# A change to a kernel

A Trainium2 kernel in raw Bass. Each change is traced through the code before it is run; then its result is given, and at the end why.

## The inputs

From the reference program:

~~~python
kernel_name = 'mk_sandwich_d2_jaxref_r8_c45b1c'
~~~

The reference program's inputs, by name, type and shape:

~~~text
L0_attn_X: float32 [2, 1024, 256]
L0_attn_Wq: float32 [256, 256]
L0_attn_bq: float32 [256]
L0_attn_Wk: float32 [256, 256]
L0_attn_bk: float32 [256]
L0_attn_Wv: float32 [256, 256]
L0_attn_bv: float32 [256]
L0_attn_Wo: float32 [256, 256]
L0_attn_bo: float32 [256]
L0_ffn_w_gate: int8 [256, 1024]
L0_ffn_w_up: int8 [256, 1024]
L0_ffn_w_down: int8 [1024, 256]
L0_ffn_s_gate: float32 [1024]
L0_ffn_s_up: float32 [1024]
L0_ffn_s_down: float32 [256]
L1_attn_W: float32 [256, 768]
L1_attn_b: float32 [768]
L1_ffn_w1: float32 [1024, 256]
L1_ffn_b1: float32 [1024]
L1_ffn_w2: float32 [256, 1024]
L1_ffn_b2: float32 [256]
~~~

## The kernel

This version passes the check below. Parts that the changes do not touch are left out, as marked.

~~~python
from contextlib import ExitStack
import numpy as np
from concourse import mybir
F32 = mybir.dt.float32
F16 = mybir.dt.float16
BF16 = mybir.dt.bfloat16
I8 = mybir.dt.int8
ALU = mybir.AluOpType
ACT = mybir.ActivationFunctionType
AX_X = mybir.AxisListType.X
P = 128
HEADS = 16
QUAD = 4
BANK = 512
EPS = 1e-5
QUANT_EPS = 1e-8
XS = 16.0
WS = 64.0
QS = 16.0
FS = 1.0 / 16.0
BIG = 3.0e38
TWICE_QQ = float(np.array([QS * QS] * 2, np.float16).view(np.float32)[0])
class Tally:
    def __init__(self, sem, step=1):
        self.sem, self.step, self.count, self.value = sem, step, 0, {}
    def mark(self, *key):
        self.count += self.step
        self.value[key] = self.count
def sandwich(nc, x_in, wq, wk, wv, wo, bqk, bv, bo, wg, wu, wd, sg, su, sd, w2, b2qkv, w1t, b1, w2t, b2, out):
    B, S, D = x_in.shape
    TOK = B * S
    NT = TOK // P
    CH = BANK
    TC = CH // P
    NC = TOK // CH
    CB = S // CH
    KC = D // P
    DH = D // HEADS
    INTER = 4 * wg.shape[1]
    FB = INTER // P
    NQ = HEADS // QUAD
    NQUADS = B * NQ
    KT = S // P
    NST = 3
    assert D == KC * P and DH * 8 == P and QUAD * 32 == P and CB == 2 and NC == 4
    whole = ExitStack()
    with whole:
        def sem(name):
            return whole.enter_context(nc.semaphore(name))
        def sb(stack, name, shape, dt):
            return stack.enter_context(nc.sbuf_tensor(name, shape, dt))
        def pb(stack, name, shape, dt):
            return stack.enter_context(nc.psum_tensor(name, shape, dt))
# ... lines 54 to 61 left out
        wu16 = sb(whole, "wu16", [P, KC, INTER], F16)
# ... lines 63 to 77 left out
        t32 = y[:].rearrange("p i d -> p (i d)").rearrange("p (a c) -> p a c", a=2)
# ... lines 79 to 84 left out
        scratch = nc.dram_tensor("qk_scratch", [HEADS, 4 * DH, TOK], F16, kind="Internal")
        den_scr = nc.dram_tensor("den_scratch", [NQUADS, QUAD, S], F32, kind="Internal")
        rec_scr = nc.dram_tensor("rec_scratch", [NQUADS, QUAD, S], F32, kind="Internal")
# ... lines 88 to 108 left out
        def then(engine, name, instruction):
            steps[name] += 1
            instruction.then_inc(step_sem[name], 1)
            engine.wait_ge(step_sem[name], steps[name])
        def ln_rows(dve, mv, stats, tiles):
            for i, t in enumerate(tiles):
                last = nc.vector.bn_stats(stats[:, i, :], t)
            then(dve, "dve", last)
            for i in range(len(tiles)):
                last = nc.vector.bn_aggr(mv[:, i, :], stats[:, i, :])
            return last
        life = ExitStack()
        VW = DH + 1
        assert (NQUADS - 1) % NST == 1
        LOADS = (((0, slice(0, 2 * DH)), (2 * DH, slice(0, DH))),
                 ((0, slice(2 * DH, 3 * DH)), (DH, slice(2 * DH, 4 * DH))))
        QK_ROWS, ROWS = 3 * DH, 3 * DH + 2
        HALF = P // 2
# ... lines 127 to 139 left out
        ps = pb(whole, "ps", [P, 8, BANK], F32)
# ... lines 141 to 156 left out
        xt_lo0 = sb(ph, "xt_lo0", [P, 2, KC, CH], F16)
        qk16 = sb(ph, "qk16", [P, 2, 4, KC, CH], F16)
        ps_t = ps[:, 0:KC, :]
        ps_v = ps[:, 2, :].rearrange("p (i d) -> p i d", i=2)
        ps_q = (ps[:, 3, :], ps[:, 7, :])
        ps_w = ps[:, 7, 0:2]
        stats_done = sem("p0_stats_done")
        rstd_done = sem("p0_rstd_done")
# ... lines 165 to 167 left out
        xt_lo_done = sem("p0_xt_lo_done")
        w0_hi_done = sem("w0_hi_done")
        w0_done = sem("w0_done")
        qk_made = sem("qk_made")
        qk_t32 = sem("qk_t32")
        qk_hi = sem("qk_hi")
        qk_lo = sem("qk_lo")
        v_made = sem("v_made")
        v_done = sem("v_done")
        wsum_done = sem("wsum_done")
        scales_made = sem("scales_made")
# ... lines 179 to 193 left out
        KINDS = [([(t, 0, 4)], (slice(t, t + 1), slice(0, 4))) for t in range(TC, KT)]
# ... lines 195 to 197 left out
        DIAGONAL = len(KINDS) - 2
        PAIRS = [(pair, kind) for pair in range(2) for kind in range(len(KINDS))]
        MAXES = 2 * len(PAIRS)
        assert sum(n for k in KINDS for _, _, n in k[0]) == KT * (KT + 1) // 2
        UNITS = [(c, j) for c in range(CB) for j in range(TC * (c + 1))]
        NU = len(UNITS)
        DIAGS = [u for u, (c, j) in enumerate(UNITS) if j >= TC * c]
        JOBS = [("q", 2, 3), ("v", 2, 1), ("q", 3, 0), ("q", 3, 1), ("v", 3, 0), ("q", 3, 2), ("q", 3, 3), ("v", 3, 1)]
        PIECES_AT = {job: (4 * n + 4, 4 * n + 6) for n, job in enumerate(JOBS)}
        PLAN = ((0, 2, 2), (0, 2, 0), (0, 2, 0), (0, 2, 0), (0, 2, 2), (0, 2, 2),
                (0, 2, 2), (0, 2, 2), (0, 2, 2), (0, 2, 0), (0, 2, 0), (0, 2, 0))
        assert sum(map(sum, PLAN)) == MAXES
        def pieces_by(n, slot):
            i, u = divmod(n, NU)
            return (i + 1) * MAXES + LEAD + sum(map(sum, PLAN[:u])) + sum(PLAN[u][:slot])
        LEAD = 8
        LAG = 2
# ... lines 215 to 233 left out
        def width(u):
            c, j = UNITS[u]
            first = max(CH * c, P * j)
            return first, CH * (c + 1) - first
        def max_slot(i, n):
            return (i * (MAXES + 1) + n) % 3
# ... lines 240 to 242 left out
        NH, NA = 6, 4
# ... lines 244 to 258 left out
        ORDER = []
        for word in (
                "WO:0.0 WO:0.1 WO:0.2 WO:0.3 STAT0:0 ADD0:0 LNS1:0 LNN1:0 TURN1:0 LOW1:0 WO:1.0 GU:0.0 WO:1.1 GU:0.1 "
                "WO:1.2 WO:1.3 GU:0.2 RECIP:7 STAT0:1 GU:0.3 GU:0.4 ADD0:1 NORM:7 GU:0.5 LNS1:1 GU:0.6 GU:0.7 TURN1:1 "
                "WO:2.0 WO:2.1 LNN1:1 WO:2.2 LOW1:1 GU:1.0 WO:2.3 GU:1.1 DOWN1:0.0 STAT0:2 GU:1.2 DOWN1:0.1 DOWN1:0.2 "
                "DOWN1:0.3 ADD0:2 GU:1.3 LNS1:2 STAT1:0 WO:3.0 GU:1.4 WO:3.1 WO:3.2 LNN1:2 WO:3.3 ADD1:0 TURN1:2 GU:1.5 "
                "STAT0:3 GU:1.6 LOW1:2 GU:1.7 GU:2.0 GU:2.1 GU:2.2 ADD0:3 GU:2.3 DOWN1:1.0 GU:2.4 DOWN1:1.1 LNS1:3 GU:2.5 "
# ... lines 266 to 278 left out
        LAST = NU * (NQUADS - 1)
        EARLY_TILE = {LAST + u: i for i, u in enumerate((0, 1, 2, 3))}
        EARLY_TURN = LAST + 10
        FIRST, LATE = ORDER[:TC + 6], ORDER[TC + 6:]
        assert FIRST[0][0] == "WO" and FIRST[-2][0] == "TURN1"
        SLOTTED = ("WO", "TURN1", "DOWN1", "TURN2", "BACK", "TURN3", "DOWN3")
        TILED = ("WO", "DOWN1", "DOWN3")
# ... lines 286 to 288 left out
        NPAIR = {"GU": FB, "QKV": 3, "UP": FB // 2}
        BLOCKED = [s for s in ORDER if s[0] in NPAIR]
        pair_use = {s: n for n, s in enumerate(BLOCKED)}
        def numbered(*kinds):
            return {s: n for n, s in enumerate(s for s in ORDER if s[0].rstrip("0123") in kinds)}
        outs, lns, turns = numbered("STAT"), numbered("LNN"), numbered("TURN")
        adds = {("STAT" + s[0][-1], *s[1:]): n + 1 for s, n in numbered("ADD").items()}
        def part_of(s):
            return slice(0, TC) if len(s) == 2 else slice(TC // 2 * s[2], TC // 2 * (s[2] + 1))
        HIDDEN = [(s[0], s[1], f) for s in BLOCKED if s[0] != "QKV"
# ... lines 299 to 301 left out
        BEFORE = {"LNS1": "STAT0", "LNS2": "STAT1", "LNS3": "STAT2", "GU": "TURN1", "QKV": "TURN2", "UP": "TURN3",
# ... lines 303 to 328 left out
        GATED = with_lag("GU", 1)
        HIGH = with_lag("GU", 1) | with_lag("UP", 2)
        LOW = with_lag("GU", 4) | with_lag("UP", 2)
        xn_turned = [filled[t] for t in turns]
        def high_half(engine, m):
            n = hiddens[HIDDEN[m][0:2]]
            engine.wait_ge(h32_done, m + 1)
            if n >= 2 and HIDDEN[m][2] == 0:
                engine.wait_ge(slot_made, down_made[n - 2])
            src, dst = h32[:, m % NH, :], h_hi[:, n % 2, HIDDEN[m][2], :]
            if HIDDEN[m][0] == "GU":
                nc.scalar.activation(dst, src, ACT.Copy).then_inc(hi_done, 1)
            else:
                nc.vector.tensor_copy(dst, src).then_inc(hi_done, 1)
# ... lines 343 to 372 left out
        def slot_index(n):
            return 0 if n < 2 else n % 2
        def slot_of(s):
            return ps_slot[slot_index(slot_use[s[0:2]])]
        def pair_of(key):
            return ps_blk[pair_use[key] % 2]
        with nc.Block() as block:
            @block.sync
            def _(sp):
                def stacks(i, *which):
                    b, g = i // NQ, i % NQ
                    m = g * QUAD * DH // P
                    if i % NQ == m * P // (QUAD * DH):
                        for c in range(CB * b, CB * (b + 1)):
                            sp.wait_ge(qk_stored[c][m], 16 * 4)
                    if i >= NST:
                        sp.wait_ge(scores_made, 2 * NU * (i - NST + 1))
                    if i < NST:
                        sp.wait_ge(stack_rows, i + 1)
                    rows = scratch[g * QUAD:(g + 1) * QUAD, :, b * S:(b + 1) * S].rearrange("(p f) r t -> f r p t", f=2)
                    for w in which:
                        for r, part in LOADS[w]:
                            for f in range(2):
                                at, n = f * HALF + r, part.stop - part.start
                                sp.dma_start((q_st, k_st)[w][i % NST][at:at + n], rows[f, part])\
                                    .then_inc(stacks_in[i % NST], 16)
                def max_rows(i):
                    sp.wait_ge(max_split, i + 1)
                    for r in range(2):
                        sp.dma_start(q_st[i % NST][QK_ROWS + r:P:HALF].rearrange("f p (t n) -> f (p t) n", n=P),
                                     max_hl[:, i % 2, r, :]).then_inc(max_rows_in[i % 2], 16)
                def store_den(i):
                    sp.wait_ge(o_copied, CB * (i + 1))
                    sp.dma_start(den_scr[i], o_sb[DH:P:32, i % 2, :]).then_inc(den_out, 16)
                def load_den(i):
                    sp.wait_ge(den_out, 16 * (i + 1))
                    sp.dma_start(den[:, i % 2, :], den_scr[i].rearrange("h (a b) -> (h a) b", b=32)).then_inc(den_in, 16)
                def spread_den(i):
                    sp.wait_ge(rec_done, i + 1)
                    sp.dma_start(rec_scr[i].rearrange("h (a b) -> (h a) b", b=32), den[:, i % 2, :]).then_inc(rec_out, 16)
                    sp.wait_ge(rec_out, 16 * (i + 1))
                    if i >= 2:
                        sp.wait_ge(attn_done, i - 1)
                    for h in range(QUAD):
                        sp.dma_start(rec_b[32 * h:32 * h + 32, i % 2, :],
                                     rec_scr[i, h, :].partition_broadcast(32)).then_inc(rec_in[i % 2], 16)
                def gather(i):
                    sp.wait_ge(attn_done, i + 1)
                    b, g = divmod(i, NQ)
                    for h in range(QUAD):
                        k, row = divmod((QUAD * g + h) * DH, P)
                        sp.dma_start(attn[row:row + DH, k, b * S:(b + 1) * S], o_sb[32 * h:32 * h + DH, i % 2, :])\
                            .then_inc(attn_in[i % 2], 16)
                def load_x(c):
                    src = x_in.rearrange("b (n p) d -> p (b n) d", p=P)[:, TC * c:TC * (c + 1), :]
                    sp.dma_start(x[:, TC * c:TC * (c + 1), :], src).then_inc(x_loaded[c], 16)
                def store_qk(c, blocks):
                    for u in blocks:
                        m = u // 2
                        heads = scratch[m * P // DH:(m + 1) * P // DH, :, c * CH:(c + 1) * CH]
                        for a, made in ((2 * (u % 2), qk_hi), (2 * (u % 2) + 1, qk_lo)):
                            sp.wait_ge(made, 4 * c + u + 1)
                            sp.dma_start(heads[:, a * DH:(a + 1) * DH, :], qk16[:, c % 2, a, m, :]).then_inc(qk_stored[c][m], 16)
                for c in range(NC):
                    load_x(c)
# ... lines 438 to 441 left out
                for dst, src in ((sg_sb, sg), (su_sb, su), (b1_sb, b1), (bl_sb, b2qkv)):
                    sp.dma_start(dst[:], src).then_inc(small_loaded, 16)
                for dst, src in ((sd_b, sd), (b2_b, b2)):
                    sp.dma_start(dst[:], src.partition_broadcast(P)).then_inc(small_loaded, 16)
                sp.dma_start(wo_sb[:], wo.rearrange("(k p) n -> p k n", p=P)).then_inc(wo_loaded, 16)
                sp.dma_start(bo_b[:], bo.partition_broadcast(P)).then_inc(small_loaded, 16)
                sp.wait_ge(w0_done, 1)
                for n, w in enumerate((wg, wu, wd)):
                    sp.dma_start(i8_words[:, n, :].rearrange("p (k n) -> p k n", n=w.shape[1]),
                                 w.rearrange("(k p) n -> p k n", p=P)).then_inc(i8_loaded, 16)
                store_qk(0, range(4))
                store_qk(1, range(2))
                stacks(0, 0, 1)
                store_qk(1, range(2, 4))
                stacks(1, 0, 1)
                store_qk(2, range(4))
                stacks(2, 0, 1)
                store_qk(3, range(4))
                max_rows(0)
                for i in range(NQUADS):
# ... lines 462 to 489 left out
            def _(pe):
                def take_slot(s):
                    n = slot_use[s[0:2]]
                    if n == 0:
                        pe.wait_ge(max_split, NQUADS)
                    elif n == 3:
                        pe.wait_ge(o_copied, CB * NQUADS)
                    else:
                        pe.wait_ge(*freed[used[n - 1 if n <= 2 else n - 2]])
                    return slot_of(s)
                def take_pair(key):
                    if pair_use[key] >= 2:
                        pe.wait_ge(*pair_freed[pair_use[key] - 2])
                    elif pair_use[key] == 0:
                        pe.wait_ge(exp_done, 2 * NU * NQUADS)
                    return pair_of(key)
                def blocks(s, halves):
                    par = turns[(BEFORE[s[0]], s[1])] % 2
                    ps = take_pair(s)
                    for i, (terms, col) in enumerate(halves):
                        cols = slice(col * P, (col + 1) * P)
                        jobs = [(w, r, k) for k in range(KC) for w, r in terms]
                        for j, (w, r, k) in enumerate(jobs):
                            last = nc.tensor.matmul(ps[:, i, :], w[:, k, cols], r[:, par, k, :],
                                                    start=j == 0, stop=j == len(jobs) - 1)
                    last.then_inc(pair_made, 1)
                def project(s):
                    c, i = s[1:3]
                    if i == 0:
# ... lines 519 to 521 left out
                        for arrived in attn_in:
                            pe.wait_ge(arrived, 16 * QUAD * (NQ // 2) * (c // CB + 1))
                        take_slot(s)
                    rows = slice((TC * c + i) * P, (TC * c + i + 1) * P)
# ... lines 526 to 580 left out
                def masks(out, half):
                    rows = slice(half * HALF, (half + 1) * HALF)
                    at = half * HALF
                    lower, upper = out[:], out.rearrange("p (b n) -> p b n", n=P)[:, :, HALF:]
                    return ((lower, pick[rows, HALF:HALF + P], behind[rows, :, at:at + P]),
                            (upper, pick[rows, 0:P], behind[rows, :, at:at + HALF]))
# ... lines 587 to 619 left out
                def turn_max(i):
                    pe.wait_ge(max_full, i + 1)
                    nc.tensor.transpose(ps_m[0:QUAD * KT, max_slot(i, MAXES), 0:P],
                                        rowmax[:, i % 2].rearrange("p h t -> p (h t)"), ident[:]).then_inc(max_turned, 1)
                def scores(i, u, pair):
                    c, j = UNITS[u]
                    first, w = width(u)
                    if u == 0 and pair == 0:
                        pe.wait_ge(max_rows_in[i % 2], 32 * (i // 2 + 1))
                        if i == 0:
                            pe.wait_ge(xt_lo_done, NC)
                            pe.wait_ge(qk_t32, 4 * NC)
                            pe.wait_ge(v_done, 2 * NC)
                    n = 2 * (i * NU + u) + pair
                    if n >= 2:
# ... lines 635 to 640 left out
                def product(i, u):
# ... lines 642 to 648 left out
                    if u in DIAGS:
                        pe.wait_ge(masked, i * len(DIAGS) + DIAGS.index(u) + 1)
                    if j == 0 and i * CB + c >= 1:
                        pe.wait_ge(o_copied, i * CB + c)
                    at = first - CH * c
                    tile = (i // NQ) * KT + j
# ... lines 655 to 660 left out
                issued = [0]
                def pieces(stop):
                    start, stop = issued[0], min(stop, NQUADS * MAXES)
                    issued[0] = max(start, stop)
                    for m in range(start, stop, 2):
                        i, k = divmod(m, MAXES)
                        piece_pair(i, k)
                        if k == 0 and i:
                            turn_max(i - 1)
                    if start < NQUADS * MAXES <= stop:
                        turn_max(NQUADS - 1)
                def turn(c):
                    pe.wait_ge(xn_done, c + 1)
                    pe.wait_ge(consts, 3)
                    if c >= 1:
                        pe.wait_ge(xt_lo_done, c)
                    for i in range(TC):
                        for k in range(KC):
                            last = nc.tensor.transpose(ps_t[:, k, i * P:(i + 1) * P], xn[:, c % 2, i, k * P:(k + 1) * P],
                                                       ident[:])
                    last.then_inc(turned, 1)
                def make_qk(c, u, between=0):
                    n = 4 * c + u
                    if u == 0:
                        pe.wait_ge(w0_done, 1)
                        pe.wait_ge(xt_lo_done, c + 1)
                    if n >= 2:
                        pe.wait_ge(qk_t32, n - 1)
                    hi, lo = xt_hi0[:, c % 2], xt_lo0[:, c % 2]
                    cols = slice(D * (u % 2) + (u // 2) * P, D * (u % 2) + (u // 2 + 1) * P)
                    terms = [(w, r, k) for k in range(KC) for w, r in ((w0_hi, hi), (w0_hi, lo), (w0_lo, hi))]
                    for j, (w, r, k) in enumerate(terms):
                        if 2 * j == len(terms):
                            pieces(between)
                        last = nc.tensor.matmul(ps_q[u % 2], w[:, k, cols], r[:, k, :], start=j == 0, stop=j == len(terms) - 1)
                    last.then_inc(qk_made, 1)
                def make_v(c, half, between=0):
                    if 2 * c + half:
                        pe.wait_ge(v_done, 2 * c + half)
                    hi, lo = xt_hi0[:, c % 2], xt_lo0[:, c % 2]
                    for i in range(2):
                        if i:
                            pieces(between)
                        rows = slice((2 * half + i) * P, (2 * half + i + 1) * P)
                        terms = [(r, w, k) for k in range(KC) for r, w in ((hi, w0_hi), (hi, w0_lo), (lo, w0_hi))]
                        for j, (r, w, k) in enumerate(terms):
                            last = nc.tensor.matmul(ps_v[:, i, :], r[:, k, rows], w[:, k, 2 * D:3 * D],
                                                    start=j == 0, stop=j == len(terms) - 1)
                    last.then_inc(v_made, 1)
                turn(0)
                for c in range(CB + 1):
                    for u in range(4 if c < CB else 3):
                        make_qk(c, u)
                        if u == 0:
                            turn(c + 1)
                        if u % 2:
                            make_v(c, u // 2)
                pieces(2)
                for kind, c, n in JOBS:
                    between, behind_it = PIECES_AT[kind, c, n]
                    if kind == "q":
                        make_qk(c, n, between)
                    else:
                        make_v(c, n, between)
                    pieces(behind_it)
                pieces(pieces_by(0, 0))
                pe.wait_ge(act_step, 2)
                pe.wait_ge(qk_t32, 4 * NC)
                nc.tensor.matmul(ps_w, ones[:], wsum[:], start=True, stop=True).then_inc(wsum_all, 1)
                for n in range(NQUADS * NU):
                    i, u = divmod(n, NU)
# ... lines 732 to 746 left out
            def _(act):
                sc = 1.0 / (XS * WS)
                def stage(s):
# ... lines 750 to 774 left out
                    elif kind == "QKV" and s[2] < 2:
                        f = s[2]
                        act.wait_ge(pair_made, pair_use[s] + 1)
                        for i in range(2):
# ... lines 779 to 782 left out
                            else:
                                if c >= 1:
                                    act.wait_ge(kv_done, 2 * (c - 1) + i + 1)
                                nc.scalar.activation(kt32[:, i, :], src, ACT.Identity, bias=bias, scale=sc).then_inc(k_done, 1)
                            if 4 * c + 2 * f + i:
                                act.wait_ge(q_done, 4 * c + 2 * f + i)
# ... lines 789 to 793 left out
                def copy_out(n):
                    i, c = divmod(n, CB)
                    act.wait_ge(pv_done, i * NU + (TC if c == 0 else NU))
                    if i >= 2 and c == 0:
                        act.wait_ge(attn_in[i % 2], 16 * QUAD * (i // 2))
                    nc.scalar.activation(o_sb[:, i % 2, c * CH:(c + 1) * CH], ps_o, ACT.Copy).then_inc(o_copied, 1)
# ... lines 800 to 805 left out
                def high(c):
                    act.wait_ge(turned, c + 1)
                    if c >= 2:
                        act.wait_ge(v_made, 2 * (c - 1))
                        act.wait_ge(qk_made, 4 * (c - 1))
                    nc.scalar.activation(xt_hi0[:, c % 2], ps_t, ACT.Copy).then_inc(xt_hi_done, 1)
                def weight_sum(i):
                    act.wait_ge(tern_loaded, 32)
                    then(act, "act", nc.scalar.activation(below[:], w12f[:, i, :], ACT.Abs, accum_out=wsum[:, i:i + 1]))
                def widen(n, dst):
                    act.wait_ge(i8_loaded, 48)
                    nc.scalar.activation(dst[:].rearrange("p a b -> p (a b)"), i8[:, n, :], ACT.Copy).then_inc(i8_cast, 1)
                high(0)
                act.wait_ge(bq_done, 1)
                for c in range(NC):
                    for u in range(4):
                        n, a, m = 4 * c + u, u % 2, u // 2
                        act.wait_ge(qk_made, n + 1)
                        if n >= 2:
                            act.wait_ge(qk_lo, n - 1)
                        nc.scalar.activation(t32[:, n % 2, :], ps_q[u % 2], ACT.Identity,
                                             bias=bqk16[:, 2 * a + m:2 * a + m + 1], scale=QS / (XS * WS)).then_inc(qk_t32, 1)
                        act.wait_ge(qk_t32, n + 1)
                        if c >= 2:
                            act.wait_ge(qk_stored[c - 2][m], 16 * 4)
                        nc.scalar.activation(qk16[:, c % 2, 2 * a, m, :], t32[:, n % 2, :], ACT.Copy).then_inc(qk_hi, 1)
                        if u == 0 and c + 1 < NC:
                            high(c + 1)
                        if (c, u) == (2, 2):
                            weight_sum(0)
                        elif (c, u) == (2, 3):
                            weight_sum(1)
                        elif (c, u) == (3, 0):
                            act.wait_ge(wl_loaded, 16)
                            nc.scalar.activation(wl_hi[:], wlf[:], ACT.Copy, scale=WS).then_inc(wl_hi_done, 1)
                        elif (c, u) == (3, 1):
                            widen(0, wg16)
                        elif (c, u) == (3, 2):
                            widen(1, wu16)
                widen(2, wd16)
                act.wait_ge(wsum_all, 1)
                nc.scalar.activation(thr[:, 0, :], ps_w, ACT.Copy, scale=1.0 / (D * INTER)).then_inc(wsum_done, 1)
# ... lines 848 to 870 left out
            def _(pool):
                def rstd(var, dst, scale, done):
                    then(pool, "pool", nc.gpsimd.tensor_scalar(dst, var, EPS, None, ALU.add))
                    last = nc.gpsimd.tensor_tensor(dst, dst, minus_half[:, 0:dst.shape[1]], ALU.pow)
                    if scale != 1.0:
                        then(pool, "pool", last)
                        last = nc.gpsimd.tensor_scalar(dst, dst, scale, None, ALU.mult)
                    last.then_inc(done, 1)
                def stage(s):
# ... lines 880 to 894 left out
                    elif kind == "FACTOR":
                        b = c
                        pool.wait_ge(q_done, 4 * CB * (b + 1))
                        pool.wait_ge(kv_done, 2 * CB * (b + 1))
                        t = tot[:, b]
                        then(pool, "pool", nc.gpsimd.tensor_tensor(t, sums[:, :, :, CB * b], sums[:, :, :, CB * b + 1], ALU.add))
# ... lines 901 to 904 left out
                    for m in LOW.get(s, ()):
# ... lines 906 to 909 left out
                        nc.gpsimd.tensor_tensor(h_lo[:, n % 2, f, :], h32[:, m % NH, :], h_hi[:, n % 2, f, :],
                                                ALU.subtract).then_inc(lo_done, 1)
                def normalise(i):
                    pool.wait_ge(rec_in[i % 2], 16 * QUAD * (i // 2 + 1))
                    pool.wait_ge(o_copied, CB * (i + 1))
                    nc.gpsimd.tensor_tensor(o_sb[:, i % 2, :], o_sb[:, i % 2, :], rec_b[:, i % 2, :], ALU.mult).then_inc(attn_done, 1)
                then(pool, "pool", nc.gpsimd.memset(ident[:], 0.0))
# ... lines 917 to 928 left out
                def rstd_of(c):
                    pool.wait_ge(stats_done, c + 1)
                    if c >= 2:
                        pool.wait_ge(xn_done, c - 1)
                    r = rstd0[:, c % 2, :]
                    then(pool, "pool", nc.gpsimd.tensor_scalar(r, mv0[:, c % 2, :, 1], EPS, None, ALU.add))
                    then(pool, "pool", nc.gpsimd.tensor_tensor(r, r, minus_half[:, 0:TC], ALU.pow))
                    nc.gpsimd.tensor_scalar(r, r, XS, None, ALU.mult).then_inc(rstd_done, 1)
# ... lines 937 to 944 left out
                for half in range(2):
                    rows = slice(half * HALF, (half + 1) * HALF)
                    nc.gpsimd.tensor_copy(pick[rows, HALF:P], ident[rows, rows]).then_inc(masks_made, 1)
                    pool.wait_ge(masks_made, 3 + half)
                nc.gpsimd.memset(v_aug[:, :, 0:HEADS * VW].rearrange("p n (h e) -> p n h e", e=VW)[:, :, :, DH], 1.0).then_inc(v_ones, 1)
                nc.gpsimd.memset(v_aug[:, :, HEADS * VW:], 1.0).then_inc(v_ones, 1)
                def bias_parts(n, b):
                    rest = below[:, 0:4 * D].bitcast(F32).rearrange("p (n d) -> p n d", n=2)
                    then(pool, "pool", nc.gpsimd.tensor_copy(bias3[:, n, :], b[:]))
                    then(pool, "pool", nc.gpsimd.tensor_tensor(rest[:, n, :], b[:], bias3[:, n, :], ALU.subtract))
                    then(pool, "pool", nc.gpsimd.tensor_copy(bias3[32:64, n, :], rest[32:64, n, :]))
                    then(pool, "pool", nc.gpsimd.tensor_copy(bias3[64:96, n, :], rest[64:96, n, :]))
                    then(pool, "pool", nc.gpsimd.tensor_tensor(rest[64:96, n, :], rest[64:96, n, :], bias3[64:96, n, :],
                                                               ALU.subtract))
                    nc.gpsimd.tensor_copy(bias3[64:96, n, :], rest[64:96, n, :]).then_inc(bias_made, 1)
                    pool.wait_ge(bias_made, n + 1)
                for c in range(2, NC):
                    rstd_of(c)
                for c in range(NC):
                    for u in range(4):
                        n, a, m = 4 * c + u, u % 2, u // 2
                        pool.wait_ge(qk_hi, n + 1)
                        if c >= 2:
                            pool.wait_ge(qk_stored[c - 2][m], 16 * 4)
# ... lines 969 to 1002 left out
            def _(dve):
                def stage(s):
# ... lines 1005 to 1008 left out
                    elif kind.startswith("STAT"):
# ... lines 1010 to 1018 left out
                        if outs[s]:
                            dve.wait_ge(owed_done, min(outs[s], 3 * NC))
                        src = src[:, part]
                        if kind == "STAT1":
                            row = sd_b[:].unsqueeze(1).broadcast_to([P, TC, D])
                            nc.vector.tensor_tensor(y[:], src, row, ALU.mult).then_inc(slot_free, 1)
                            dve.wait_ge(*freed[source])
                            src = y
# ... lines 1027 to 1099 left out
                    if kind in ("UP", "DOWN3"):
                        for m in HIGH.get(s, ()):
                            high_half(dve, m)
                def maxima(i, n):
                    pair, kind = PAIRS[n // 2]
                    h, (blocks, (tiles, slots)) = 2 * (n % 2) + pair, KINDS[kind]
                    dve.wait_ge(max_made, i * MAXES + n + 1)
                    if i == 0 and n == 0:
                        dve.wait_ge(masks_made, 1)
                    dst = parts[:, i % 2, h, tiles, slots]
                    src = ps_m[:, max_slot(i, n), :].rearrange("p (a b k) -> p a b k", a=dst.shape[1], b=dst.shape[2])
                    nc.vector.tensor_reduce(dst, src, axis=AX_X, op=ALU.max).then_inc(max_read, 1)
                def finish_max(i):
                    dve.wait_ge(max_read, MAXES * (i + 1))
                    nc.vector.tensor_reduce(rowmax[:, i % 2], parts[:, i % 2], axis=AX_X, op=ALU.max).then_inc(max_full, 1)
                def split_max(i):
                    dve.wait_ge(max_turned, i + 1)
                    if i >= 2:
                        dve.wait_ge(max_rows_in[i % 2], 32 * (i // 2))
                    src = ps_m[0:QUAD * KT, max_slot(i, MAXES), 0:P]
                    hi, lo = max_hl[:, i % 2, 0, :], max_hl[:, i % 2, 1, :]
                    then(dve, "dve", nc.vector.tensor_scalar(hi, src, -1.0 / (QS * QS), None, ALU.mult))
                    nc.vector.scalar_tensor_tensor(lo, src, -1.0 / (QS * QS), hi, ALU.mult, ALU.subtract).then_inc(max_split, 1)
                def reciprocals(i):
                    dve.wait_ge(den_in, 16 * (i + 1))
                    nc.vector.reciprocal(den[:, i % 2, :], den[:, i % 2, :]).then_inc(rec_done, 1)
                def ternary(n):
                    if n == 0:
                        dve.wait_ge(tern_loaded, 32)
                        dve.wait_ge(thr_made, 1)
                        dve.wait_ge(act_step, 2)
                        dve.wait_ge(bias_made, 2)
                    then(dve, "dve", nc.vector.tensor_scalar(below[:], w12f[:, n, :], thr[:, 1, n:n + 1], None, ALU.is_lt))
                    then(dve, "dve", nc.vector.scalar_tensor_tensor(
                        (w1_16, w2_16)[n][:].rearrange("p a b -> p (a b)"), w12f[:, n, :], thr[:, 0, n:n + 1], below[:],
                        ALU.is_gt, ALU.subtract))
                def ln(c):
                    dve.wait_ge(x_loaded[c], 16)
                    if c >= 2:
                        dve.wait_ge(rstd_done, c - 1)
                        dve.wait_ge(stats_done, c)
                    ln_rows(dve, mv0[:, c % 2], stats0, [x[:, TC * c + i, :] for i in range(TC)]).then_inc(stats_done, 1)
                def normalise(c):
                    dve.wait_ge(rstd_done, c + 1)
                    dve.wait_ge(stats_done, c + 1)
                    if c >= 2:
                        dve.wait_ge(turned, c - 1)
                    for i in range(TC):
                        last = nc.vector.tensor_scalar(xn[:, c % 2, i, :], x[:, TC * c + i, :], mv0[:, c % 2, i, 0:1],
                                                       rstd0[:, c % 2, i:i + 1], ALU.subtract, ALU.mult)
                    last.then_inc(xn_done, 1)
                def low(c):
                    dve.wait_ge(xt_hi_done, c + 1)
                    if c >= 2:
                        dve.wait_ge(v_made, 2 * (c - 1))
                        dve.wait_ge(qk_made, 4 * (c - 1))
                    nc.vector.tensor_tensor(xt_lo0[:, c % 2], ps_t, xt_hi0[:, c % 2], ALU.subtract).then_inc(xt_lo_done, 1)
                def copy_v(c, half):
                    dve.wait_ge(v_made, 2 * c + half + 1)
                    if c == 0:
                        dve.wait_ge(bqk_loaded, 32)
                    for i in range(2):
                        last = nc.vector.scalar_tensor_tensor(
                            v_aug[:, TC * c + 2 * half + i, 0:HEADS * VW].rearrange("p (h e) -> p h e", e=VW)[:, :, 0:DH],
                            ps_v[:, i, :].rearrange("p (h d) -> p h d", d=DH),
                            1.0 / (XS * WS), bv_b[:].rearrange("p (h d) -> p h d", d=DH), ALU.mult, ALU.add)
                    last.then_inc(v_done, 1)
                ln(0)
                normalise(0)
# ... lines 1169 to 1177 left out
                for c in range(2, NC):
                    ln(c)
                begun = 0
                for c in range(NC):
                    if c + 1 < NC:
                        low(c + 1)
                    for half in range(2):
                        if ("v", c, half) in PIECES_AT:
                            upto = PIECES_AT["v", c, half][0]
                            for n in range(begun, upto):
                                maxima(0, n)
                            begun = upto
                        copy_v(c, half)
                        if half == 0 and c + 2 < NC:
                            normalise(c + 2)
                for i in range(NQUADS):
                    for n in range(begun if i == 0 else 0, MAXES):
                        maxima(i, n)
# ... lines 1196 to 1209 left out
def kernel(**inputs):
# ... lines 1211 to 1215 left out
    def columns(v):
        return np.ascontiguousarray(v.reshape(-1, 128).T)
    def words(v):
        return np.ascontiguousarray(v).view(np.int32)
# ... lines 1220 to 1231 left out
    for name, v in arrays.items():
        v = np.ascontiguousarray(v)
        fed[f"in_{name}"] = v
        args.append(nc.dram_tensor(f"in_{name}", list(v.shape), mb.dt.from_np(v.dtype), kind="ExternalInput").ap())
    shape = a["L0_attn_X"].shape
    out = nc.dram_tensor("out_x", list(shape), mb.dt.float32, kind="ExternalOutput").ap()
# ... lines 1238 to 1240 left out
~~~

## The check

Each version is built for the chip and then run in the instruction-level simulator with its race detector on. The run must end, and the outputs must be finite and agree with the reference within bounds. A version can fail by a data race, a semaphore race, a deadlock, NaN or inf, wrong values, a read of memory that it has not written, or a refusal by the build. The simulator fills memory that was never written with NaN and refuses most reads of bytes that still belong to an earlier tile.

## Change 1, to the kernel above

~~~diff
--- before.py
+++ after.py
@@ -157,8 +157,7 @@
         xt_lo0 = sb(ph, "xt_lo0", [P, 2, KC, CH], F16)
         qk16 = sb(ph, "qk16", [P, 2, 4, KC, CH], F16)
         ps_t = ps[:, 0:KC, :]
-        ps_v = ps[:, 2, :].rearrange("p (i d) -> p i d", i=2)
-        ps_q = (ps[:, 3, :], ps[:, 7, :])
+        ps_job = (ps[:, 2, :], ps[:, 7, :])
         ps_w = ps[:, 7, 0:2]
         stats_done = sem("p0_stats_done")
         rstd_done = sem("p0_rstd_done")
@@ -168,11 +167,10 @@
         xt_lo_done = sem("p0_xt_lo_done")
         w0_hi_done = sem("w0_hi_done")
         w0_done = sem("w0_done")
-        qk_made = sem("qk_made")
+        job_made = sem("job_made")
         qk_t32 = sem("qk_t32")
         qk_hi = sem("qk_hi")
         qk_lo = sem("qk_lo")
-        v_made = sem("v_made")
         v_done = sem("v_done")
         wsum_done = sem("wsum_done")
         scales_made = sem("scales_made")
@@ -202,8 +200,23 @@
         UNITS = [(c, j) for c in range(CB) for j in range(TC * (c + 1))]
         NU = len(UNITS)
         DIAGS = [u for u, (c, j) in enumerate(UNITS) if j >= TC * c]
-        JOBS = [("q", 2, 3), ("v", 2, 1), ("q", 3, 0), ("q", 3, 1), ("v", 3, 0), ("q", 3, 2), ("q", 3, 3), ("v", 3, 1)]
-        PIECES_AT = {job: (4 * n + 4, 4 * n + 6) for n, job in enumerate(JOBS)}
+        STEPS = []
+        for word in ("T0 q0.0 T1 q0.1 q1.0 q1.1 v0.0 v0.1 q0.2 q0.3 T2 v1.0 "
+                     "v1.1 q1.2 q1.3 T3 q2.0 v2.0 q2.1 q2.2 q2.3 v2.1 q3.0 v3.0 q3.1 q3.2 q3.3 v3.1").split():
+            STEPS.append((word[0], *(int(n) for n in word[1:].split("."))))
+        JOBS = [step for step in STEPS if step[0] != "T"]
+        job = {step: n for n, step in enumerate(JOBS)}
+        q_use = {step[1:]: n for n, step in enumerate(step for step in JOBS if step[0] == "q")}
+        v_use = {step[1:]: n for n, step in enumerate(step for step in JOBS if step[0] == "v")}
+        last_of = [max(n for step, n in job.items() if step[1] == c) for c in range(NC)]
+        BEGIN = job["v", 1, 0]
+        PAIRS_AT = {}
+        for n in range(BEGIN + 1, len(JOBS)):
+            at = 2 * (n - BEGIN - 1)
+            PAIRS_AT[JOBS[n]] = tuple(1 + (len(PAIRS) - 1) * (at + h) // (2 * (len(JOBS) - BEGIN - 1)) for h in (1, 2))
+        assert PAIRS_AT[JOBS[-1]][1] == len(PAIRS)
+        def bank_of(step):
+            return ps_job[job[step] % 2]
         PLAN = ((0, 2, 2), (0, 2, 0), (0, 2, 0), (0, 2, 0), (0, 2, 2), (0, 2, 2),
                 (0, 2, 2), (0, 2, 2), (0, 2, 2), (0, 2, 0), (0, 2, 0), (0, 2, 0))
         assert sum(map(sum, PLAN)) == MAXES
@@ -431,7 +444,7 @@
                         m = u // 2
                         heads = scratch[m * P // DH:(m + 1) * P // DH, :, c * CH:(c + 1) * CH]
                         for a, made in ((2 * (u % 2), qk_hi), (2 * (u % 2) + 1, qk_lo)):
-                            sp.wait_ge(made, 4 * c + u + 1)
+                            sp.wait_ge(made, q_use[c, u] + 1)
                             sp.dma_start(heads[:, a * DH:(a + 1) * DH, :], qk16[:, c % 2, a, m, :]).then_inc(qk_stored[c][m], 16)
                 for c in range(NC):
                     load_x(c)
@@ -449,13 +462,14 @@
                 for n, w in enumerate((wg, wu, wd)):
                     sp.dma_start(i8_words[:, n, :].rearrange("p (k n) -> p k n", n=w.shape[1]),
                                  w.rearrange("(k p) n -> p k n", p=P)).then_inc(i8_loaded, 16)
-                store_qk(0, range(4))
+                store_qk(0, range(2))
                 store_qk(1, range(2))
                 stacks(0, 0, 1)
+                stacks(1, 0, 1)
+                store_qk(0, range(2, 4))
                 store_qk(1, range(2, 4))
-                stacks(1, 0, 1)
+                stacks(2, 0, 1)
                 store_qk(2, range(4))
-                stacks(2, 0, 1)
                 store_qk(3, range(4))
                 max_rows(0)
                 for i in range(NQUADS):
@@ -679,24 +693,31 @@
                             last = nc.tensor.transpose(ps_t[:, k, i * P:(i + 1) * P], xn[:, c % 2, i, k * P:(k + 1) * P],
                                                        ident[:])
                     last.then_inc(turned, 1)
-                def make_qk(c, u, between=0):
-                    n = 4 * c + u
-                    if u == 0:
+                def take_bank(step):
+                    if job[step] < 2:
                         pe.wait_ge(w0_done, 1)
-                        pe.wait_ge(xt_lo_done, c + 1)
-                    if n >= 2:
-                        pe.wait_ge(qk_t32, n - 1)
+                    else:
+                        freed_by = JOBS[job[step] - 2]
+                        if freed_by[0] == "q":
+                            pe.wait_ge(qk_t32, q_use[freed_by[1:]] + 1)
+                        else:
+                            pe.wait_ge(v_done, v_use[freed_by[1:]] + 1)
+                    pe.wait_ge(xt_lo_done, step[1] + 1)
+                    return bank_of(step)
+                def make_qk(step, between):
+                    c, u = step[1:]
+                    to = take_bank(step)
                     hi, lo = xt_hi0[:, c % 2], xt_lo0[:, c % 2]
                     cols = slice(D * (u % 2) + (u // 2) * P, D * (u % 2) + (u // 2 + 1) * P)
                     terms = [(w, r, k) for k in range(KC) for w, r in ((w0_hi, hi), (w0_hi, lo), (w0_lo, hi))]
                     for j, (w, r, k) in enumerate(terms):
                         if 2 * j == len(terms):
                             pieces(between)
-                        last = nc.tensor.matmul(ps_q[u % 2], w[:, k, cols], r[:, k, :], start=j == 0, stop=j == len(terms) - 1)
-                    last.then_inc(qk_made, 1)
-                def make_v(c, half, between=0):
-                    if 2 * c + half:
-                        pe.wait_ge(v_done, 2 * c + half)
+                        last = nc.tensor.matmul(to, w[:, k, cols], r[:, k, :], start=j == 0, stop=j == len(terms) - 1)
+                    last.then_inc(job_made, 1)
+                def make_v(step, between):
+                    c, half = step[1:]
+                    to = take_bank(step).rearrange("p (i d) -> p i d", i=2)
                     hi, lo = xt_hi0[:, c % 2], xt_lo0[:, c % 2]
                     for i in range(2):
                         if i:
@@ -704,25 +725,22 @@
                         rows = slice((2 * half + i) * P, (2 * half + i + 1) * P)
                         terms = [(r, w, k) for k in range(KC) for r, w in ((hi, w0_hi), (hi, w0_lo), (lo, w0_hi))]
                         for j, (r, w, k) in enumerate(terms):
-                            last = nc.tensor.matmul(ps_v[:, i, :], r[:, k, rows], w[:, k, 2 * D:3 * D],
+                            last = nc.tensor.matmul(to[:, i, :], r[:, k, rows], w[:, k, 2 * D:3 * D],
                                                     start=j == 0, stop=j == len(terms) - 1)
-                    last.then_inc(v_made, 1)
-                turn(0)
-                for c in range(CB + 1):
-                    for u in range(4 if c < CB else 3):
-                        make_qk(c, u)
-                        if u == 0:
-                            turn(c + 1)
-                        if u % 2:
-                            make_v(c, u // 2)
-                pieces(2)
-                for kind, c, n in JOBS:
-                    between, behind_it = PIECES_AT[kind, c, n]
-                    if kind == "q":
-                        make_qk(c, n, between)
+                    last.then_inc(job_made, 1)
+                PIECES = 2
+                for step in STEPS:
+                    between, behind_it = (PIECES * n for n in PAIRS_AT.get(step, (0, 0)))
+                    if step[0] == "T":
+                        turn(step[1])
+                    elif step[0] == "q":
+                        make_qk(step, between)
                     else:
-                        make_v(c, n, between)
-                    pieces(behind_it)
+                        make_v(step, between)
+                    if step == JOBS[BEGIN]:
+                        pieces(PIECES)
+                    else:
+                        pieces(behind_it)
                 pieces(pieces_by(0, 0))
                 pe.wait_ge(act_step, 2)
                 pe.wait_ge(qk_t32, 4 * NC)
@@ -806,8 +824,7 @@
                 def high(c):
                     act.wait_ge(turned, c + 1)
                     if c >= 2:
-                        act.wait_ge(v_made, 2 * (c - 1))
-                        act.wait_ge(qk_made, 4 * (c - 1))
+                        act.wait_ge(job_made, last_of[c - 2] + 1)
                     nc.scalar.activation(xt_hi0[:, c % 2], ps_t, ACT.Copy).then_inc(xt_hi_done, 1)
                 def weight_sum(i):
                     act.wait_ge(tern_loaded, 32)
@@ -817,31 +834,31 @@
                     nc.scalar.activation(dst[:].rearrange("p a b -> p (a b)"), i8[:, n, :], ACT.Copy).then_inc(i8_cast, 1)
                 high(0)
                 act.wait_ge(bq_done, 1)
-                for c in range(NC):
-                    for u in range(4):
-                        n, a, m = 4 * c + u, u % 2, u // 2
-                        act.wait_ge(qk_made, n + 1)
+                for kind, *at in STEPS:
+                    if kind == "T" and at[0]:
+                        high(at[0])
+                    elif kind == "q":
+                        c, u = at
+                        n, a, m = q_use[c, u], u % 2, u // 2
+                        act.wait_ge(job_made, job[kind, c, u] + 1)
                         if n >= 2:
                             act.wait_ge(qk_lo, n - 1)
-                        nc.scalar.activation(t32[:, n % 2, :], ps_q[u % 2], ACT.Identity,
+                        nc.scalar.activation(t32[:, n % 2, :], bank_of(("q", c, u)), ACT.Identity,
                                              bias=bqk16[:, 2 * a + m:2 * a + m + 1], scale=QS / (XS * WS)).then_inc(qk_t32, 1)
                         act.wait_ge(qk_t32, n + 1)
                         if c >= 2:
                             act.wait_ge(qk_stored[c - 2][m], 16 * 4)
                         nc.scalar.activation(qk16[:, c % 2, 2 * a, m, :], t32[:, n % 2, :], ACT.Copy).then_inc(qk_hi, 1)
-                        if u == 0 and c + 1 < NC:
-                            high(c + 1)
-                        if (c, u) == (2, 2):
+                        if (c, u) == (2, 1):
                             weight_sum(0)
                         elif (c, u) == (2, 3):
                             weight_sum(1)
                         elif (c, u) == (3, 0):
                             act.wait_ge(wl_loaded, 16)
                             nc.scalar.activation(wl_hi[:], wlf[:], ACT.Copy, scale=WS).then_inc(wl_hi_done, 1)
-                        elif (c, u) == (3, 1):
+                        elif (c, u) == (3, 2):
                             widen(0, wg16)
-                        elif (c, u) == (3, 2):
-                            widen(1, wu16)
+                widen(1, wu16)
                 widen(2, wd16)
                 act.wait_ge(wsum_all, 1)
                 nc.scalar.activation(thr[:, 0, :], ps_w, ACT.Copy, scale=1.0 / (D * INTER)).then_inc(wsum_done, 1)
@@ -960,9 +977,10 @@
                     pool.wait_ge(bias_made, n + 1)
                 for c in range(2, NC):
                     rstd_of(c)
-                for c in range(NC):
-                    for u in range(4):
-                        n, a, m = 4 * c + u, u % 2, u // 2
+                for kind, *at in JOBS:
+                    if kind == "q":
+                        c, u = at
+                        n, a, m = q_use[c, u], u % 2, u // 2
                         pool.wait_ge(qk_hi, n + 1)
                         if c >= 2:
                             pool.wait_ge(qk_stored[c - 2][m], 16 * 4)
@@ -1151,17 +1169,17 @@
                 def low(c):
                     dve.wait_ge(xt_hi_done, c + 1)
                     if c >= 2:
-                        dve.wait_ge(v_made, 2 * (c - 1))
-                        dve.wait_ge(qk_made, 4 * (c - 1))
+                        dve.wait_ge(job_made, last_of[c - 2] + 1)
                     nc.vector.tensor_tensor(xt_lo0[:, c % 2], ps_t, xt_hi0[:, c % 2], ALU.subtract).then_inc(xt_lo_done, 1)
                 def copy_v(c, half):
-                    dve.wait_ge(v_made, 2 * c + half + 1)
+                    dve.wait_ge(job_made, job["v", c, half] + 1)
                     if c == 0:
                         dve.wait_ge(bqk_loaded, 32)
+                    src = bank_of(("v", c, half)).rearrange("p (i d) -> p i d", i=2)
                     for i in range(2):
                         last = nc.vector.scalar_tensor_tensor(
                             v_aug[:, TC * c + 2 * half + i, 0:HEADS * VW].rearrange("p (h e) -> p h e", e=VW)[:, :, 0:DH],
-                            ps_v[:, i, :].rearrange("p (h d) -> p h d", d=DH),
+                            src[:, i, :].rearrange("p (h d) -> p h d", d=DH),
                             1.0 / (XS * WS), bv_b[:].rearrange("p (h d) -> p h d", d=DH), ALU.mult, ALU.add)
                     last.then_inc(v_done, 1)
                 ln(0)
@@ -1178,18 +1196,18 @@
                 for c in range(2, NC):
                     ln(c)
                 begun = 0
-                for c in range(NC):
-                    if c + 1 < NC:
-                        low(c + 1)
-                    for half in range(2):
-                        if ("v", c, half) in PIECES_AT:
-                            upto = PIECES_AT["v", c, half][0]
+                for step in STEPS:
+                    if step[0] == "T" and step[1]:
+                        low(step[1])
+                        if step[1] + 1 < NC:
+                            normalise(step[1] + 1)
+                    elif step[0] == "v":
+                        if step in PAIRS_AT:
+                            upto = 2 * PAIRS_AT[step][0]
                             for n in range(begun, upto):
                                 maxima(0, n)
                             begun = upto
-                        copy_v(c, half)
-                        if half == 0 and c + 2 < NC:
-                            normalise(c + 2)
+                        copy_v(*step[1:])
                 for i in range(NQUADS):
                     for n in range(begun if i == 0 else 0, MAXES):
                         maxima(i, n)
~~~

### Trace

1. Hunks in order.
- PSUM views: `ps_v` (bank 2) and `ps_q` (banks 3, 7) become `ps_job` (banks 2, 7).
- Semaphores: `qk_made` and `v_made` merge into `job_made`.
- Tables: `STEPS`, `JOBS`, `job`, `q_use`, `v_use`, `last_of`, `BEGIN`, `PAIRS_AT` and `bank_of` replace the old `JOBS` and `PIECES_AT`.
- SP: `store_qk` waits by `q_use`, and the store and stack order changes.
- PE: `take_bank` is added, `make_qk` and `make_v` take a step, and one loop over `STEPS` replaces the old loops. `pieces` starts after v1.0.
- ACT: `high` waits on `job_made`, the loop follows `STEPS`, and `weight_sum` and `widen` move.
- Pool: the low-half loop follows `JOBS`.
- DVE: `low` and `copy_v` wait on `job_made`, and the loop over `STEPS` places `low`, `normalise`, `maxima` and `copy_v`.

2. Tables. The jobs are q0.0=0, q0.1=1, q1.0=2, q1.1=3, v0.0=4, v0.1=5, q0.2=6, q0.3=7, v1.0=8, v1.1=9, q1.2=10, q1.3=11, q2.0=12, v2.0=13, ..., v3.1=23. `last_of[0]` is 7 and `last_of[1]` is 11. `BEGIN` is 8. The `PLAN` sum is 4+2+2+2+4+4+4+4+4+2+2+2 = 36, so `MAXES`=36 and `len(PAIRS)`=18. The divisor in `PAIRS_AT` is 2*15=30. Job 23 gives 1+17*30//30 = 18, so the assert holds.

3. Job banks. Do two jobs collide in one bank? Job n uses bank 2 or 7 by parity. `take_bank` waits for the reader of job n-2, for example job 6 on `v_done` >= `v_use[0,0]+1` = 1, and job 8 (v1.0) on `qk_t32` >= `q_use[0,2]+1` = 5. ACT and DVE walk the same order, so the counts name the right reads. Each q or v read waits for `job_made` at index+1. Closed.

4. Input buffers. `high(2)` overwrites the hi half for chunk 0 after `job_made` >= 8, when q0.3 is made. `low(2)` has the same wait. `low(0)`'s read of that hi half is covered because `turn(2)` waits for `xt_lo_done` >= 2 and `high(2)` waits for `turned` >= 3. For chunk 3 the threshold is 12, met by q1.3. Closed.

5. SP order. `stacks(0)` needs `qk_stored[0][0]` and `[1][0]` at 64; these come from `store_qk(0, range(2))` and `store_qk(1, range(2))`, four DMAs of 16 each. `stacks(2)` needs m=1, stored just before it by the two `range(2, 4)` calls. The waits by `q_use` are 1,2 then 3,4, then 5,6 then 7,8. No cycle appears there.

6. Bank 7 at `ps_w`. Job 23 is v3.1 in bank 7, yet `ps_w` waits only for `act_step` and `qk_t32` >= 16. Could it meet `copy_v(3, 1)`? Before it, `pieces(pieces_by(0, 0))` reaches 36+8 = 44. DVE runs maxima 0..33, then `copy_v(3, 1)`, then the rest. The three maxima slots cannot hold pieces up to 43 unless DVE has read well past 34. The Trainium skill's PSUM page says the VectorE queue is strict FIFO. The exact wait is in `piece_pair`, which is left out. With a slot wait there, this closes.

7. Maxima slots against the new start of pieces. `max_slot(0, n)` is n % 3: three slots, each read by DVE's `maxima(0, n)`, which increments `max_read`. Run PE by hand:
- after job 8, `pieces(PIECES)` issues pieces 0 and 1 in slots 0 and 1.
- job 9 (v1.1): at=0 gives 1+17*1//30 = 1 and 1+17*2//30 = 2, so between=2 and behind=4. Pieces 2 and 3 follow it, in slots 2 and 0.
- job 10 (q1.2): at=2 gives 1+51//30 = 2 and 1+68//30 = 3, so between=4 and behind=6. Pieces 4 and 5 follow it, in slots 1 and 2.
- job 11 (q1.3): at=4 gives 1+85//30 = 3 and 1+102//30 = 4, so between=6 and behind=8. Pieces 6 and 7 follow it.
- only then does `STEPS` reach T3, `turn(3)`.

8. DVE over the same stretch. At v1.0 the step is not in `PAIRS_AT`, so only `copy_v(1, 0)` runs. At v1.1, `upto` = 2*1 = 2: `maxima(0, 0)`, `maxima(0, 1)`, then `copy_v(1, 1)`. The q steps do nothing on DVE. The next DVE action is T3: `low(3)`, which begins with `dve.wait_ge(xt_hi_done, c + 1)`, that is 4. Maxima 2 onward come only at v2.0, where at=8 gives 1+153//30 = 6 and `upto` = 12.

9. Can `low(3)` proceed? `xt_hi_done` = 4 comes from ACT's `high(3)`, which waits `act.wait_ge(turned, c + 1)` = 4. That count comes only from PE's `turn(3)`, which stands behind pieces(6) and pieces(8) in PE program order. Piece 5 needs slot 2, which holds piece 2, unread: `max_read` stands at 2 and at least 3 is needed. Pieces 6 and 7 would need slots 0 and 1, holding pieces 3 and 4, also unread.

10. Is there another reader or slot? `maxima` is the shown increment of `max_read`, and its source is `ps_m[:, max_slot(i, n), :]`. The wait before reuse is in the left-out `piece_pair`, but the passing kernel issues 36 pieces and more through three slots and needs such a wait to be free of races. With it, the cycle is PE (piece 5) -> DVE (`maxima(0, 2)`) -> DVE queue head `low(3)` -> ACT `high(3)` -> PE `turn(3)`. Every arm is program order or an explicit semaphore wait, so timing cannot avoid it.

11. Did the earlier layout have this cycle? There all turns, T3 included, were issued before `pieces(2)`, and `low(3)` stood before any maxima. Starting pieces after v1.0 places up to eight pieces ahead of T3, while DVE reads only two before its T3 work. The schedule tables thus disagree between the engines.

12. Remaining places. `weight_sum(0)` at (2,1) writes `below` after the `qk_lo` >= 8 wait, likely one which lies behind Pool's `bias_parts`; ordered. `widen(1)` after the loop delays its increment only. `normalise(3)` at T2 waits `turned` >= 2, already issued; `rstd_of(3)` needs `xn_done` >= 2, available. None fails sooner.

13. Weighing. The certain fault is the four-arm cycle around piece 5 in q1.2's trailing pieces, met on every schedule before chunk 3 is turned. The bank 7 reuse is ordered through the slots and is never reached. The forecast is a hang, with PE waiting for a read of piece 2 and DVE waiting for `xt_hi_done` 4.

Verdict before the run: it deadlocks (chance of passing: 5 in 100).

### Result

The version deadlocked.

~~~text
DeadlockException: Deadlock detected!
simulate(): machine quiescent with 10 timeline(s) still parked — deadlock:
  Core 0: ACT waits for PE, PE waits for DVE, DVE waits for ACT.
  Core 0: ACT is stuck at I-4204 (EventSemaphore, just before kernel.py:846): job_made (Sem137) is 11 and must be >= 12. PE I-556 (Matmult, kernel.py:716) would add 1, but comes 8 instructions after I-547, where PE is stuck; 12 more instructions would add to it.
  Core 0: PE is stuck at I-547 (Matmult, kernel.py:631): max_read (Sem154) is 2 and must be >= 3. DVE I-5881 (TensorReduce, kernel.py:1129) would add 1, but comes 2 instructions after I-5878, where DVE is stuck; 285 more instructions would add to it.
  Core 0: DVE is stuck at I-5878 (EventSemaphore, just before kernel.py:1173): p0_xt_hi_done (Sem133) is 3 and must be >= 4. ACT I-4210 (Activation, kernel.py:828) would add 1, but comes 4 instructions after I-4204, where ACT is stuck.
  Core 0: PL is stuck at I-5207 (TensorTensor, kernel.py:987): qk_hi (Sem139) is 7 and must be >= 8. ACT I-4207 (Activation, kernel.py:851) would add 1, but comes 2 instructions after I-4204, where ACT is stuck; 8 more instructions would add to it.
  Core 0: SP is stuck at I-120 (DMACopy, kernel.py:448): qk_hi (Sem139) is 7 and must be >= 8. ACT I-4207 (Activation, kernel.py:851) would add 1, but comes 2 instructions after I-4204, where ACT is 
~~~

## Trying a fix

Steps 7 to 10 found it: PE's I-547 belongs to pieces 4 and 5, which need `max_read` 3; DVE holds at `low(3)` with `p0_xt_hi_done` 3; ACT awaits job 12. DVE must read pieces issued before T3 ahead of `low(3)`; moving T3 earlier would block `high(3)` ahead of q1.3.

~~~diff
--- before.py
+++ after.py
@@ -1199,4 +1199,8 @@
                 for step in STEPS:
                     if step[0] == "T" and step[1]:
+                        upto = 2 * PAIRS_AT.get(STEPS[STEPS.index(step) - 1], (0, 0))[1]
+                        for n in range(begun, upto):
+                            maxima(0, n)
+                        begun = max(begun, upto)
                         low(step[1])
                         if step[1] + 1 < NC:
~~~

At T3 the preceding job q1.3 gives 2*4 = 8, so DVE reads pieces 2 to 7, all issued before `turn(3)`. T1 and T2 add none, and v2.0 continues from 8 to 12. Later read counts 20, 24 and 34 match PE's middle counts, so no similar cycle appears. The remaining risk is a race once hidden: `weight_sum(0)` now counts eight `qk_lo`, and the place of `bias_parts` is not printed. Chance of passing: 84 in 100.

The patched version passed the check.

The run confirms that the added reads on DVE end the hang; nothing was run on a chip. The patch cures the fault, but "must read pieces issued before T3" asks too much: piece 7 needs `max_read` 5, so maxima 2 to 4 suffice. The patch also puts 5 to 7 ahead of `low(3)`, which ending the hang does not require. "ACT awaits job 12" should name job 11, q1.3. By the printed order, starting `pieces` after T3 would also remove this cycle, but it would take back the early start; that was not run.

## Why change 1 failed

The rule that decides the case comes from the code and, for the wait in the left-out `piece_pair`, from the message: DVE must read a score slot before PE can refill it, and each engine runs its program in order. In the passing kernel all four turns precede `pieces(2)`, and `low(3)` precedes every `maxima`.

A chip would hang too: the cycle consists of semaphore waits and in-order queues, and the Trainium skill's page on debugging hangs lists unsatisfiable waits as a cause. Not run on a chip.

The trace in hindsight. The forecast was right, and steps 7 to 9 decided it by counting pieces against `maxima` ahead of T3.

What step 9 says of `high(3)` and `turn(3)` is true of the code, but step 10 closes the cycle with an arm that the run did not reach. It has "-> ACT `high(3)` -> PE `turn(3)`", but ACT is still parked in front of q1.3's read, so the closing arm is q1.3's matmuls. `turn(3)` is only a later obstacle.

Steps 6 and 10 rested on the left-out `piece_pair`. The message settles that PE does wait there for DVE's reads. It does not settle the bank 7 reuse at `ps_w`, which was never reached; the patched version passed with that reuse. Step 12's "which lies behind Pool's `bias_parts`; ordered" rested on left-out lines too, because the calls of `bias_parts` are not printed, and it has the order the wrong way round: they come at (3, 0) and (3, 2), behind a Pool wait for `act_step` >= 2, so after both calls of `weight_sum`; the patched version passed with that reuse of `below`.

To carry over. When work that needs slots drained by another engine is moved ahead of a step that the draining engine waits for, directly or through a third engine, count the pieces issued before that step, less the number of slots, against the pieces drained before that wait, including the steps where the draining engine does nothing.
